# A change to a kernel

A Trainium2 kernel in raw Bass. Each change is traced through the code before it is run; then its result is given, and at the end why.

## The inputs

The reference program's inputs, by name, type and shape:

~~~text
x: float32 [4, 128, 512]
ctx_1024: float32 [4, 2048, 512]
L0_xattn_cos: float32 [2048, 32]
L0_xattn_sin: float32 [2048, 32]
L0_xattn_ln_lat_g: float32 [512]
L0_xattn_ln_lat_b: float32 [512]
L0_xattn_ln_ctx_g: float32 [512]
L0_xattn_ln_ctx_b: float32 [512]
L0_xattn_Wq: float32 [512, 1024]
L0_xattn_Wkv: float32 [512, 2048]
L0_xattn_Wo: float32 [1024, 512]
L0_xattn_bo: float32 [512]
L0_attn_qkv_w: float32 [512, 1536]
L0_attn_qkv_b: float32 [1536]
L0_attn_proj_w: float32 [512, 512]
L0_attn_proj_b: float32 [512]
L0_ffn_router_w: float32 [512, 8]
L0_ffn_sg: float32 [512, 512]
L0_ffn_su: float32 [512, 512]
L0_ffn_sd: float32 [512, 512]
L0_ffn_wg: float32 [8, 512, 512]
L0_ffn_wu: float32 [8, 512, 512]
L0_ffn_wd: float32 [8, 512, 512]
~~~

## The kernel

This version passes the check below. Parts that the changes do not touch are left out, as marked.

~~~python
from contextlib import ExitStack
import concourse.bass as bass
from concourse import mybir
from concourse.alu_op_type import AluOpType as ALU
F32 = mybir.dt.float32
F32R = mybir.dt.float32r
U32 = mybir.dt.uint32
I32 = mybir.dt.int32
ACT = mybir.ActivationFunctionType
AX_X = mybir.AxisListType.X
P = 128
BATCH = 4
QUERIES = 128
CTX = 2048
DIM = 512
KT = DIM // P
EPS = 1e-5
HEADS = 16
DHEAD = 64
HALF = DHEAD // 2
INNER = HEADS * DHEAD
CLIP = 11.0
SCALE = DHEAD ** -0.5
CHUNK = 512
ROW_TILES = CHUNK // P
CHUNKS = CTX // CHUNK
STEPS = 8
BSTEPS = STEPS * CHUNKS
PAIRS = HEADS // 2
# ... lines 30 to 32 left out
LHEADS = 16
# ... lines 34 to 36 left out
EXPERTS = 8
# ... lines 38 to 41 left out
TOKENS = BATCH * QUERIES
def wait(eng, sem, value):
    if isinstance(value, int) and value <= 0:
        return
    eng.wait_ge(sem, value)
def context_rows(nc, ctx, d, keep):
    def sb(name, shape, dt=F32):
        return ctx.enter_context(nc.sbuf_tensor(name, shape, dt))
    def sem(name):
        return ctx.enter_context(nc.semaphore(name))
# ... lines 52 to 61 left out
    r["x_lo"] = sb("x_lo", [P, 2, KT, CHUNK], F32R)
# ... lines 63 to 68 left out
    r["tr_ready"] = sem("tr_ready")
    r["full_ready"] = sem("full_ready")
    r["hi_ready"] = sem("hi_ready")
# ... lines 72 to 74 left out
    wait(sp, r["tr_ready"], tile - (ROW_TILES - 1))
# ... lines 76 to 97 left out
        tr = nc.tensor.transpose(r["ps_tr"][:, k, :], r["row_in"][:, slot, k * P:(k + 1) * P], r["ident"][:])
    tr.then_inc(r["tr_ready"], 1)
def scale_row_tile(nc, r, dve, tile, slot):
    wait(dve, r["tr_ready"], tile + 1)
# ... lines 102 to 111 left out
    wait(pool, r["hi_ready"], tile + 1)
    cols = slice(slot * P, (slot + 1) * P)
    nc.gpsimd.tensor_tensor(r["x_lo"][:, buf, :, cols], r["x_full"][:, slot % 2],
                            r["x_hi"][:, buf, :, cols].bitcast(F32), ALU.subtract).then_inc(r["lo_ready"], 1)
def load_angles(sp, d, keep, chunk, slot):
    for i, n in enumerate(("cos", "sin")):
        angles = bass.AP(d[n].tensor, chunk * CHUNK, [[CTX, HALF], [0, P // HALF], [1, CHUNK]])
        sp.dma_start(keep["angles"][:, slot, i, :], angles).then_inc(keep["angles_landed"][slot], 16)
def prepare(nc, d, keep, rows):
    with ExitStack() as ctx:
        def sb(name, shape, dt=F32):
            return ctx.enter_context(nc.sbuf_tensor(name, shape, dt))
        def sem(name):
            return ctx.enter_context(nc.semaphore(name))
# ... lines 126 to 137 left out
        ps = ctx.enter_context(nc.psum_tensor("a_ps", [P, 7, 512], F32))
        rows["ps_tr"] = ctx.enter_context(nc.psum_tensor("a_ps_tr", [P, KT, P], F32))
        x_landed = [sem(f"a_x_landed{i}") for i in range(BATCH)]
# ... lines 141 to 151 left out
        tr_ready = sem("a_tr_ready")
# ... lines 153 to 204 left out
                nc.gpsimd.tensor_tensor(piece("lo", n), w_raw[:, n % 2], piece("hi", n).bitcast(F32),
                                        ALU.subtract).then_inc(raw_lo, 1)
# ... lines 207 to 242 left out
            def link(ins):
                chain[0] += 1
                ins.then_inc(dve_step, 1)
                dve.wait_ge(dve_step, chain[0])
# ... lines 247 to 294 left out
        def _(pe):
# ... lines 296 to 299 left out
                    tr = nc.tensor.transpose(ps[:, b, t * P:(t + 1) * P], x_in[:, b, t * P:(t + 1) * P], keep["ident"][:])
# ... lines 301 to 303 left out
            for m in range(PAIRS):
                if m >= 7:
                    pe.wait_ge(q_lo, m - 6)
                for t in range(KT):
                    mm = nc.tensor.matmul(ps[:, q_bank(m), :], wq[:, t, m * P:(m + 1) * P], lat_t[:, t, :],
                                          start=(t == 0), stop=(t == KT - 1))
                mm.then_inc(q_ready, 1)
                if m < ROW_TILES:
                    transpose_row_tile(nc, rows, pe, m, m)
def attend(nc, d, keep, rows):
# ... lines 314 to 321 stand in the diff
        angles, v_hi = keep["angles"], keep["v_hi"]
        x_hi, x_lo = rows["x_hi"], rows["x_lo"]
        turned = [keep["turned"], sb("turned_odd", [P, 4, CHUNK])[:]]
        def parts_of(slot):
            a_cos, b_cos, b_sin, a_sin = (turned[slot][:, i, :] for i in range(4))
            return a_cos, b_cos, b_sin, a_sin
        def highs_of(slot):
            _, _, b_sin, a_sin = parts_of(slot)
# ... lines 330 to 332 left out
        queries = sb("queries", [P, QUERY_SLOTS, 2, 2, QUERIES], F32R)
        probs = sb("probs", [P, 2, 2, CHUNK])
        p_parts = sb("p_parts", [P, 2, 2, CHUNK], F32R)
# ... lines 336 to 348 stand in the diff
        k_ready = sem("k_ready")
        k_turned = sem("k_turned")
# ... lines 351 to 353 left out
        keys_landed = [sem(f"keys_landed{i}") for i in range(2)]
# ... lines 355 to 367 left out
        attn_stored = [sem(f"attn_stored{i}") for i in range(2)]
        STORES = PAIRS // 2
        ROWS_OF_BATCH = CTX // P
        GROUPS = BSTEPS // 2
# ... lines 372 to 402 left out
        def _(sp):
            def load_queries(b, pair):
                slot = pair % QUERY_SLOTS
                for side in range(2):
                    whose = d["q_scratch"][pair % PAIRS].rearrange("(j e) b c -> b e j c", j=2)[b + pair // BSTEPS]
                    there = queries[DHEAD * side:DHEAD * (side + 1), slot].rearrange("e j w n -> e j (w n)")
# ... lines 409 to 415 stand in the diff
                    whose = b + pair // BSTEPS
                    wait(sp, attn_ready, PAIRS * whose + (m + 1))
                    sp.dma_start(d["attn_scratch"][whose][:, m * P:(m + 1) * P], attn[:, m % 2, :]).then_inc(attn_stored[m % 2], 16)
                if t % 2 == 0:
# ... lines 420 to 422 left out
                    if tile is not None:
                        wait(sp, rows["tr_ready"], b * ROWS_OF_BATCH + (tile - 3))
                        slot = tile % ROW_TILES
                        sp.dma_start(rows["row_in"][:, slot, :],
                                     rows["source"][b * ROWS_OF_BATCH + tile]).then_inc(rows["row_landed"][slot], 16)
# ... lines 428 to 430 left out
                if t % STEPS == 2 and exists(b, t - 2 + STEPS):
                    wait(sp, k_turned, b * BSTEPS + t - 2)
                    load_angles(sp, d, keep, (t // STEPS + 1) % CHUNKS, (t // STEPS + 1) % 2)
                if t % 2 == 0 and exists(b, t - 2):
                    group = b * GROUPS + (t // 2 - 1)
                    slot = (t // 2 - 1) % 2
                    a_cos, b_cos, _, _ = parts_of(slot)
                    first_hi, second_hi = highs_of(slot)
                    parts = ((rope_hi, first_hi, 1), (rope_hi, second_hi, 2),
                             (rope_lo, a_cos, 1), (rope_lo, b_cos, 2))
                    for i, (made, part, n) in enumerate(parts):
# ... lines 442 to 456 stand in the diff
        @block.gpsimd
        def _(pool):
# ... lines 459 to 469 left out
            def step(b, t):
                low_probs(b, t - VALUE_LAG)
                clip(b, t - SCORE_LAG)
                if t % 2 == 0 and exists(b, t - 2):
                    group = b * GROUPS + (t // 2 - 1)
                    slot = (t // 2 - 1) % 2
                    a_cos, b_cos, _, _ = parts_of(slot)
# ... lines 477 to 482 left out
                if tile is not None:
                    row_tile_power(nc, rows, pool, b * ROWS_OF_BATCH + tile, tile % ROW_TILES)
                tile = row_tile_of(b, t - 2)
                if tile is not None:
                    row_tile_low(nc, rows, pool, b * ROWS_OF_BATCH + tile, tile // ROW_TILES % 2, tile % ROW_TILES)
# ... lines 488 to 493 stand in the diff
                    wait(act, probs_ready, b * BSTEPS + (pair + 1))
                    wait(act, o_ready, b * BSTEPS + pair)
                    for j in range(2):
                        nc.scalar.activation(p_parts[:, 0, j, :], probs[:, pair % 2, j, :], ACT.Copy).then_inc(p_hi_ready, 1)
                pair = t - SCORE_LAG
                if exists(b, pair):
                    wait(act, s_ready, b * BSTEPS + (pair + 1))
                    wait(act, p_lo_ready, b * (2 * BSTEPS) + (2 * pair - 2))
                    nc.scalar.activation(probs[:, pair % 2].rearrange("p j (i n) -> p (j i) n", n=P),
                                         ps_s[:, :, :, 1, :].rearrange("p j i n -> p (j i) n"),
                                         ACT.Copy).then_inc(s_copied, 1)
                if exists(b, t - 1):
                    p = (t - 1) % STEPS
                    wait(act, v_ready, b * BSTEPS + t)
                    half = p // ROW_TILES
                    used = t - 1 - p - STEPS + 4 * (half + 1)
                    wait(act, o_ready, b * BSTEPS + (max(used, 1) if t >= STEPS else used))
                    nc.scalar.activation(v_hi[:, p % ROW_TILES, 8 * half:8 * half + 8, 0:DHEAD],
                                         ps_v[:, (t - 1) % 2, :].rearrange("p (h e) -> p h e", e=DHEAD), ACT.Copy).then_inc(v_hi_ready, 1)
                group = b * GROUPS + (t // 2 - 1)
                def rope_high(n):
                    if t % 2 == 0 and exists(b, t - 2):
                        slot = (t // 2 - 1) % 2
# ... lines 517 to 522 stand in the diff
                    wait(act, rows["tr_ready"], whole + 1)
                    wait(act, rows["lo_ready"], whole - 1)
                    for k in range(KT):
                        out = nc.scalar.activation(rows["x_full"][:, tile % 2, k, :], rows["ps_tr"][:, k, :], ACT.Identity,
# ... lines 527 to 529 left out
                if exists(b, pair):
# ... lines 531 to 536 stand in the diff
                    row_tile_high(nc, rows, act, b * ROWS_OF_BATCH + tile, tile // ROW_TILES % 2, tile % ROW_TILES)
            run(act, step)
        @block.vector
        def _(dve):
            def rotate(b, t):
                if not exists(b, t):
                    return
                turn = t // STEPS % 2
                a_cos, b_cos, b_sin, a_sin = parts_of(t // 2 % 2)
                if t % STEPS == 0:
                    wait(dve, keep["angles_landed"][turn], 32 * (b * (CHUNKS // 2) + (t // STEPS // 2 + 1)))
# ... lines 548 to 558 stand in the diff
                    wait(dve, k_turned, b * BSTEPS + t)
                    if n == 0:
                        nc.vector.tensor_tensor(a_cos, a_cos, b_sin, ALU.subtract).then_inc(rope_ready, 1)
                    else:
                        nc.vector.tensor_tensor(b_cos, b_cos, a_sin, ALU.add).then_inc(rope_ready, 1)
# ... lines 564 to 627 left out
        def _(pe):
# ... lines 629 to 642 left out
            def values(b, t, ks):
                if exists(b, t):
# ... lines 645 to 650 left out
                    for k in ks:
# ... lines 652 to 656 left out
                        mm = nc.tensor.matmul(out, x_lo[:, buf, k, cols], wv_hi[:, k, heads], start=False, stop=(k == KT - 1))
                    if ks[-1] == KT - 1:
                        mm.then_inc(v_ready, 1)
            def keys_of(b, t):
                if exists(b, t):
                    p = t % STEPS
                    buf = t // STEPS % 2
                    if p == 0:
                        wait(pe, rows["lo_ready"], b * ROWS_OF_BATCH + (t // STEPS + 1) * ROW_TILES)
# ... lines 666 to 674 stand in the diff
                    wait(pe, o_added, b * BSTEPS + (pair + 1))
                    if exists(b, pair + 2):
                        wait(pe, s_taken, b * BSTEPS + (pair + 3))
                    for j in range(2):
                        tr = nc.tensor.transpose(turned_sums[:, j, :], acc[:, 2 * (pair % STEPS) + j, :],
                                                 keep["ident"][0:DHEAD + 1, 0:DHEAD + 1])
                    tr.then_inc(o_turned, 1)
            def weigh(b, pair):
                if exists(b, pair):
# ... lines 684 to 686 left out
                    if tile is not None:
                        wait(pe, rows["full_ready"], b * ROWS_OF_BATCH + tile + 1)
                    wait(pe, v_stored, b * BSTEPS + (pair - m + 4 * (m // 4 + 1)))
                    for j in range(2):
                        wait(pe, p_lo_ready, b * (2 * BSTEPS) + (2 * pair + j + 1))
                        for i in range(ROW_TILES):
                            cols = slice(i * P, (i + 1) * P)
                            nc.tensor.matmul(sums[:, j, :], v_hi[:, i, 2 * m + j, :], p_parts[:, 0, j, cols],
                                             start=(i == 0), stop=False)
                            nc.tensor.matmul(sums[0:DHEAD, j, :], v_lo[:, i, 2 * m + j, :], p_parts[:, 0, j, cols],
                                             start=False, stop=False)
# ... lines 698 to 705 stand in the diff
                    if exists(b, t - VALUE_LAG - 1):
                        wait(pe, o_added, b * BSTEPS + (t - VALUE_LAG))
                    transpose_row_tile(nc, rows, pe, b * ROWS_OF_BATCH + tile, tile % ROW_TILES)
                values(b, t, (2, 3))
# ... lines 710 to 715 stand in the diff
        def sb(name, shape, dt=F32):
            return ctx.enter_context(nc.sbuf_tensor(name, shape, dt))
        def sem(name):
            return ctx.enter_context(nc.semaphore(name))
        x3, xt_hi, xt_lo = (keep[n] for n in ("x3", "xt_hi", "xt_lo"))
# ... lines 721 to 729 stand in the diff
        proj_w = sb("proj_w", [P, KT, DIM])
        router_w = sb("router_w", [P, KT, EXPERTS])
        x_norm = keep["x_norm"]
# ... lines 733 to 740 left out
        half = sb("half", [P, BATCH, 2 * LHEADS])
        block_mask = sb("block_mask", [P, P])
        peak = sb("peak", [P, BATCH])
        squares = attn
        bo, proj_b = (sb(n, [P, DIM])[:] for n in ("bo", "proj_b"))
        out_t = keep["attn_early"].rearrange("p b (t n) -> p (b t) n", n=TOKENS)
# ... lines 747 to 764 stand in the diff
        norm_ready = sem("c_norm_ready")
        x_turned = sem("c_x_turned")
# ... lines 767 to 780 left out
        hi_ready = sem("c_hi_ready")
# ... lines 782 to 789 left out
        until_keys = {i: n + 1 for n, (i, j) in enumerate(products) if j == 1}
# ... lines 791 to 798 stand in the diff
            sp.dma_start(router_w[:], tiles("router_w")).then_inc(small_landed, 16)
            for j in range(3):
                sp.dma_start(keep["split_raw"][j], tiles("qkv_w")[:, :, j * DIM:(j + 1) * DIM]).then_inc(qkv_landed[j], 16)
            sp.dma_start(proj_w[:], tiles("proj_w")).then_inc(proj_landed, 16)
            for w in (GATE, UP, DOWN):
                sp.wait_ge(qkv_lo_ready, w + 1)
                sp.dma_start(keep["split_raw"][w], d[WEIGHTS[w]][0]).then_inc(keep["split_landed"][w], 16)
            sp.wait_ge(wo_done, BATCH)
            sp.dma_start(keep["split_raw"][3], d["gate"][1]).then_inc(keep["split_landed"][3], 16)
            sp.dma_start(keep["down_room"], d["down"][1]).then_inc(keep["down_landed"][0], 16)
# ... lines 809 to 812 left out
        def _(pool):
# ... lines 814 to 831 left out
            nc.gpsimd.affine_select(out=keep["below"][:], in_=keep["below"][:], compare_op=ALU.is_gt, fill=0.0,
                                    base=0, pattern=[[1, P]], channel_multiplier=-1).then_inc(const_ready, 1)
            def powers(n, b):
# ... lines 835 to 843 stand in the diff
                powers(BATCH + b, b)
        @block.scalar
        def _(act):
            def turned(out, bank, done):
                nc.scalar.activation(out, ps[:, bank, :].rearrange("p (t n) -> p t n", n=P), ACT.Copy).then_inc(done, 1)
# ... lines 849 to 872 stand in the diff
                act.wait_ge(x_turned, BATCH + b + 1)
                cols = slice(b * P, (b + 1) * P)
                turned(x_t[:, :, cols], b, x_t_ready)
                turned(xt_hi[:, :, cols], b, hi_ready)
        @block.vector
        def _(dve):
            chain = [0]
            def link(ins):
                chain[0] += 1
                ins.then_inc(dve_step, 1)
                dve.wait_ge(dve_step, chain[0])
            def variance(source, b):
                link(nc.vector.bn_stats(stats[:, b, :], source[:, b, :]))
                link(nc.vector.bn_aggr(mean_var[:, b, :], stats[:, b, :]))
                nc.vector.tensor_scalar(var_eps[:, b:b + 1], mean_var[:, b, 1:2], EPS, None, ALU.add).then_inc(var_ready, 1)
            def normalise(source, n, b):
                dve.wait_ge(rstd_ready, n + 1)
                nc.vector.tensor_scalar(x_norm[:, b, :], source[:, b, :], mean_var[:, b, 0:1],
                                        rstd[:, b:b + 1], ALU.subtract, ALU.mult).then_inc(norm_ready, 1)
            def split_low(w):
# ... lines 893 to 916 stand in the diff
                    nc.vector.tensor_tensor(qkv_lo[i], keep["split_raw"][i], qkv_hi[i].bitcast(F32),
                                            ALU.subtract).then_inc(qkv_lo_ready, 1)
                normalise(x_res, i, b)
# ... lines 920 to 926 stand in the diff
                heads = qkv[:, b, 0:2 * DIM].rearrange("p (h e) -> p h e", e=LD)
# ... lines 928 to 934 stand in the diff
                if j == 1:
                    dve.wait_ge(squares_ready, i + 1)
                    nc.vector.tensor_reduce(sums[:, b, :], squares[b].rearrange("p (h e) -> p h e", e=LD), AX_X,
                                            ALU.add).then_inc(sums_ready, 1)
                    if i >= 1:
                        unit(i - 1)
# ... lines 941 to 947 stand in the diff
            for b in range(BATCH):
                add = nc.vector.tensor_tensor(x_res[:, b, :], x_res[:, b, :], proj_b, ALU.add)
            link(add)
# ... lines 951 to 957 left out
            for b in range(BATCH):
                cols = slice(b * P, (b + 1) * P)
                dve.wait_ge(hi_ready, BATCH + b + 1)
# ... lines 961 to 968 left out
        def _(pe):
            def turn(out_bank, source, done):
# ... lines 971 to 997 stand in the diff
                for t in range(KT):
                    cols = slice(b * P, (b + 1) * P)
                    out = ps[:, n % 8, :]
                    nc.tensor.matmul(out, xt_hi[:, t, cols], qkv_hi[j][:, t, :], start=(t == 0), stop=False)
                    nc.tensor.matmul(out, xt_hi[:, t, cols], qkv_lo[j][:, t, :], start=False, stop=False)
# ... lines 1003 to 1009 stand in the diff
                    k = qkv[:, b, DIM + g * P:DIM + (g + 1) * P]
# ... lines 1011 to 1017 stand in the diff
                    mm = nc.tensor.matmul(ps[:, b, g * P:(g + 1) * P], kv[:, g, b * P:(b + 1) * P],
                                          q_t[:, g, b * P:(b + 1) * P], start=True, stop=True)
                mm.then_inc(out_done, 1)
            pe.wait_ge(proj_landed, 16)
            for b in range(BATCH):
                pe.wait_ge(out_t_ready, b + 2 if b < BATCH - 1 else BATCH)
                for t in range(KT):
                    mm = nc.tensor.matmul(ps[:, 4 + b, :], out_t[:, t, b * P:(b + 1) * P], proj_w[:, t, :],
                                          start=(t == 0), stop=(t == KT - 1))
                mm.then_inc(proj_done, 1)
# ... lines 1028 to 1030 left out
            for b in range(BATCH):
                pe.wait_ge(x_t_ready, b + 1)
                for t in range(KT):
                    mm = nc.tensor.matmul(ps[:, 4, b * EXPERTS:(b + 1) * EXPERTS], x_t[:, t, b * P:(b + 1) * P],
                                          router_w[:, t, :], start=(t == 0), stop=(t == KT - 1))
            mm.then_inc(logits_done, 1)
def experts(nc, d, keep):
    with ExitStack() as ctx:
        def sb(name, shape, dt=F32):
            return ctx.enter_context(nc.sbuf_tensor(name, shape, dt))
        def sem(name):
# ... lines 1042 to 1054 stand in the diff
        rt_lo = sb("rt_lo", [P, 2, KT, P], F32R)
        ht = sb("ht", [P, 2, KT, P])
# ... lines 1057 to 1062 left out
        before = sb("before", [P, BATCH + 1, EXPERTS])
# ... lines 1064 to 1073 left out
        ps_gate = ctx.enter_context(nc.psum_tensor("ps_gate", [P, 2, 512], F32))
        ps_up = ctx.enter_context(nc.psum_tensor("ps_up", [P, 2, 512], F32))
        ps_y = ctx.enter_context(nc.psum_tensor("ps_y", [P, BATCH, 512], F32))
        ps_rows = ps_gate[:, 1, :].rearrange("p (t n) -> p t n", n=P)
# ... lines 1078 to 1084 stand in the diff
        silu_ready = sem("silu_ready")
        hidden_ready = sem("hidden_ready")
# ... lines 1087 to 1226 left out
            def link(ins):
                chain[0] += 1
                ins.then_inc(router_step, 1)
                dve.wait_ge(router_step, chain[0])
# ... lines 1231 to 1341 left out
            def turn(to, source, t):
                return nc.tensor.transpose(to[:, t, :], source[:, t * P:(t + 1) * P], keep["ident"][:])
# ... lines 1344 to 1422 left out
def program(nc, d):
    d["q_scratch"] = nc.dram_tensor("q_scratch", (PAIRS, P, BATCH, 2 * QUERIES), F32).ap()
    d["row_scratch"] = nc.dram_tensor("row_scratch", (BLOCKS * P, DIM), F32).ap()
    d["y_scratch"] = nc.dram_tensor("y_scratch", (BLOCKS * P, DIM), F32).ap()
    d["attn_scratch"] = nc.dram_tensor("attn_scratch", (BATCH, P, INNER), F32).ap()
    with ExitStack() as ctx:
        def sb(name, shape, dt=F32):
            return ctx.enter_context(nc.sbuf_tensor(name, shape, dt))
        def sem(name):
            return ctx.enter_context(nc.semaphore(name))
        keep = {"ident": sb("ident", [P, P]), "minus_half": sb("minus_half", [P, 8])}
        keep["x_hi"] = sb("x_hi", [P, 2, KT, CHUNK], F32R)
        room = sb("row_room", [P, BATCH - 1, INNER])
        keep["row_in"] = room[:, 0:2, :].rearrange("p a (t n) -> p (a t) n", n=DIM)
        keep["x_full"] = room[:, 2, :].rearrange("p (a t n) -> p a t n", a=2, n=P)
        keep["attn_early"], keep["attn_last"] = room[:, 0:2, :], room[:, 2, :]
# ... lines 1439 to 1460 stand in the diff
        keep["xt_lo"] = sb("xt_lo", [P, KT, TOKENS], F32R)
        keep["routed"] = sb("routed", [P, BATCH, EXPERTS])
# ... lines 1463 to 1466 left out
        keep["below"], keep["all_ones"] = (sb(n, [P, P]) for n in ("below", "all_ones"))
        keep["zeros"] = sb("zeros", [P, DIM])
# ... lines 1469 to 1480 stand in the diff
    import concourse.bacc as bacc
# ... lines 1482 to 1488 left out
    wk = wkv[:, :INNER].reshape(DIM, HEADS // 4, 4, 2, HALF).transpose(0, 1, 3, 4, 2).reshape(DIM, INNER)
# ... lines 1490 to 1510 left out
        "down": tiled(np.concatenate([a["L0_ffn_sd"][None], a["L0_ffn_wd"]])),
# ... lines 1512 to 1522 left out
~~~

## The check

Each version is built for the chip and then run in the instruction-level simulator with its race detector on. The run must end, and the outputs must be finite and agree with the reference within bounds. A version can fail by a data race, a semaphore race, a deadlock, NaN or inf, wrong values, a read of memory that it has not written, or a refusal by the build. The simulator fills memory that was never written with NaN and refuses most reads of bytes that still belong to an earlier tile.

## Change 1, to the kernel above

~~~diff
--- before.py
+++ after.py
@@ -314,8 +314,6 @@
     with ExitStack() as ctx:
         def sb(name, shape, dt=F32):
             return ctx.enter_context(nc.sbuf_tensor(name, shape, dt))
-        def psum(name, shape):
-            return ctx.enter_context(nc.psum_tensor(name, shape, F32))
         def sem(name):
             return ctx.enter_context(nc.semaphore(name))
         wk_hi, wk_lo, wv_hi, wv_lo = (keep[n] for n in ("wk_hi", "wk_lo", "wv_hi", "wv_lo"))
@@ -336,13 +334,15 @@
         acc = sb("acc", [DHEAD + 1, HEADS, QUERIES])
         recip = sb("recip", [P, 2])
         attn = sb("attn", [P, 2, 2 * DHEAD])
-        ps_s = psum("ps_s", [P, 2, ROW_TILES, 2, QUERIES])
-        ps_v = psum("ps_v", [P, 2, 512])
-        ps_k = psum("ps_k", [P, 512])
-        ps_o = psum("ps_o", [P, 512])
+        attn_whole = [keep["attn_early"][:, 0, :], keep["attn_early"][:, 1, :], sb("attn_third", [P, INNER])[:]]
+        attn_t, wo = keep["attn_t"], keep["wo"]
+        banks = keep["banks"]
+        ps_s = banks[:, 0:4, :].rearrange("p (j k) (i w n) -> p j (k i) w n", j=2, w=2, n=QUERIES)
+        ps_v, ps_k, ps_o = banks[:, 4:6, :], banks[:, 6, :], banks[:, 7, :]
         sums = ps_o[0:DHEAD + 1, 0:2 * QUERIES].rearrange("p (j n) -> p j n", n=QUERIES)
-        rows["ps_tr"] = ps_o[:].rearrange("p (t n) -> p t n", n=P)
+        rows["ps_tr"] = ps_o.rearrange("p (t n) -> p t n", n=P)
         turned_sums = ps_s[:, 0, 0:2, 0, 0:DHEAD + 1]
+        wo_banks = [ps_k, ps_v[:, 0, :], ps_v[:, 1, :]]
         v_ready = sem("v_ready")
         v_hi_ready = sem("v_hi_ready")
         v_stored = sem("v_stored")
@@ -409,7 +409,19 @@
                     sp.dma_start(there.bitcast(F32), whose).then_inc(q_landed[slot], 16)
             for i in range(2):
                 sp.wait_ge(keep["q_stored"][i], 16 * PAIRS // 2)
+            def early_loads(t):
+                if t == BSTEPS - STEPS:
+                    wait(sp, rows["tr_ready"], BATCH * ROWS_OF_BATCH)
+                    for i in range(2):
+                        wait(sp, attn_stored[i], 16 * STORES * (BATCH - 1))
+                    for i, whose in enumerate(attn_whole):
+                        sp.dma_start(whose, d["attn_scratch"][i]).then_inc(keep["attn_landed"], 16)
+                if t == BSTEPS:
+                    wait(sp, k_ready, BATCH * BSTEPS)
+                    sp.dma_start(keep["wo"], d["wo"].rearrange("(t p) n -> p t n", p=P)).then_inc(keep["wo_landed"], 16)
             def step(b, t):
+                if isinstance(b, int) and b == BATCH - 1:
+                    early_loads(t)
                 pair = t - VALUE_LAG - 2
                 if ends_batch(b, pair) and not last_batch(b, pair):
                     m = pair % STEPS
@@ -442,15 +454,6 @@
                         wait(sp, made, 2 * group + n)
                         sp.dma_start(keys[HALF * i:HALF * (i + 1), slot].bitcast(F32),
                                      part.bitcast(F32)).then_inc(keys_landed[slot], 16)
-                if isinstance(b, int) and b == BATCH - 1 and t == BSTEPS + 1:
-                    for i in range(2):
-                        wait(sp, keys_landed[i], 64 * BATCH * BSTEPS // 4)
-                    sp.dma_start(keep["wo"][:], d["wo"].rearrange("(t p) n -> p t n", p=P)).then_inc(keep["wo_landed"], 16)
-                    wait(sp, rows["tr_ready"], BATCH * ROWS_OF_BATCH)
-                    for i in range(2):
-                        wait(sp, attn_stored[i], 16 * STORES * (BATCH - 1))
-                    for early in range(2):
-                        sp.dma_start(keep["attn_early"][:, early, :], d["attn_scratch"][early]).then_inc(keep["attn_landed"], 16)
             run(sp, step)
             for i in range(2):
                 sp.wait_ge(attn_stored[i], 16 * STORES * (BATCH - 1))
@@ -488,6 +491,15 @@
             run(pool, step)
         @block.scalar
         def _(act):
+            def early_turned(n):
+                whose, half = n // 2, 1 - n % 2
+                wait(act, keep["attn_turned"], n + 1)
+                if n == 0:
+                    wait(act, keys_landed[0], 64 * BATCH * GROUPS // 2)
+                if n == 1:
+                    wait(act, k_turned, BATCH * BSTEPS)
+                nc.scalar.activation(attn_t[:, half * KT:(half + 1) * KT, whose * P:(whose + 1) * P],
+                                     ps_v[:, n % 2, :].rearrange("p (t n) -> p t n", n=P), ACT.Copy).then_inc(keep["attn_t_ready"], 1)
             def step(b, t):
                 pair = t - VALUE_LAG
                 if exists(b, pair):
@@ -517,6 +529,10 @@
                         wait(act, rope_ready, 2 * group + (n + 1))
                         nc.scalar.activation(highs_of(slot)[n], parts_of(slot)[n], ACT.Copy).then_inc(rope_hi, 1)
                 rope_high(0)
+                if isinstance(b, int) and b == BATCH - 1 and BSTEPS <= t < BSTEPS + BATCH - 1:
+                    early_turned(2 * (t - BSTEPS))
+                    if t > BSTEPS:
+                        early_turned(2 * (t - BSTEPS) + 1)
                 tile = row_tile_of(b, t)
                 if tile is not None:
                     whole = b * ROWS_OF_BATCH + tile
@@ -531,6 +547,8 @@
                     wait(act, clipped, b * BSTEPS + (pair + 1))
                     nc.scalar.activation(probs[:, pair % 2], probs[:, pair % 2], ACT.Exp, scale=SCALE).then_inc(probs_ready, 1)
                 rope_high(1)
+                if isinstance(b, int) and b == BATCH - 1 and t == BSTEPS:
+                    early_turned(1)
                 tile = row_tile_of(b, t - 1)
                 if tile is not None:
                     wait(act, k_ready, b * BSTEPS + STEPS * (tile // ROW_TILES - 1))
@@ -548,11 +566,11 @@
                 wait(dve, k_ready, b * BSTEPS + t + 1)
                 if t % 2 == 0:
                     wait(dve, keys_landed[t // 2 % 2], 64 * (b * (GROUPS // 2) + t // 4))
-                    nc.vector.tensor_tensor(a_cos, ps_k[:], angles[:, turn, 0, :], ALU.mult)
-                    nc.vector.tensor_tensor(a_sin, ps_k[:], angles[:, turn, 1, :], ALU.mult).then_inc(k_turned, 1)
+                    nc.vector.tensor_tensor(a_cos, ps_k, angles[:, turn, 0, :], ALU.mult)
+                    nc.vector.tensor_tensor(a_sin, ps_k, angles[:, turn, 1, :], ALU.mult).then_inc(k_turned, 1)
                 else:
-                    nc.vector.tensor_tensor(b_sin, ps_k[:], angles[:, turn, 1, :], ALU.mult)
-                    nc.vector.tensor_tensor(b_cos, ps_k[:], angles[:, turn, 0, :], ALU.mult).then_inc(k_turned, 1)
+                    nc.vector.tensor_tensor(b_sin, ps_k, angles[:, turn, 1, :], ALU.mult)
+                    nc.vector.tensor_tensor(b_cos, ps_k, angles[:, turn, 0, :], ALU.mult).then_inc(k_turned, 1)
             def combine(b, t, n):
                 if t % 2 == 0 and exists(b, t - 2):
                     a_cos, b_cos, b_sin, a_sin = parts_of((t // 2 - 1) % 2)
@@ -666,9 +684,9 @@
                     wait(pe, k_turned, b * BSTEPS + t)
                     for k in range(KT):
                         cols = slice(p * P, (p + 1) * P)
-                        nc.tensor.matmul(ps_k[:], wk_hi[:, k, cols], x_hi[:, buf, k, :], start=(k == 0), stop=False)
-                        nc.tensor.matmul(ps_k[:], wk_hi[:, k, cols], x_lo[:, buf, k, :], start=False, stop=False)
-                        mm = nc.tensor.matmul(ps_k[:], wk_lo[:, k, cols], x_hi[:, buf, k, :], start=False, stop=(k == KT - 1))
+                        nc.tensor.matmul(ps_k, wk_hi[:, k, cols], x_hi[:, buf, k, :], start=(k == 0), stop=False)
+                        nc.tensor.matmul(ps_k, wk_hi[:, k, cols], x_lo[:, buf, k, :], start=False, stop=False)
+                        mm = nc.tensor.matmul(ps_k, wk_lo[:, k, cols], x_hi[:, buf, k, :], start=False, stop=(k == KT - 1))
                     mm.then_inc(k_ready, 1)
             def turn_sums(b, pair):
                 if ends_batch(b, pair):
@@ -698,8 +716,44 @@
                             mm = nc.tensor.matmul(sums[:, j, :], v_hi[:, i, 2 * m + j, :], p_parts[:, 1, j, cols],
                                                   start=False, stop=(i == ROW_TILES - 1))
                     mm.then_inc(o_ready, 1)
+            def turn_early(n):
+                whose, half = n // 2, 1 - n % 2
+                if n == 0:
+                    wait(pe, keep["attn_landed"], 16 * (BATCH - 1))
+                wait(pe, v_stored, BATCH * BSTEPS - 1 + n % 2)
+                if n >= 2:
+                    wait(pe, keep["attn_t_ready"], n - 1)
+                for k in range(KT):
+                    cols = slice((half * KT + k) * P, (half * KT + k + 1) * P)
+                    tr = nc.tensor.transpose(ps_v[:, n % 2, k * P:(k + 1) * P], attn_whole[whose][:, cols], keep["ident"][:])
+                tr.then_inc(keep["attn_turned"], 1)
+            def project_early(whose, half):
+                if half == 0:
+                    wait(pe, keep["wo_landed"], 16)
+                    wait(pe, k_turned, BATCH * BSTEPS)
+                    wait(pe, keep["attn_t_ready"], 2 * (BATCH - 1) if whose else 2)
+                for k in range(half * KT, (half + 1) * KT):
+                    mm = nc.tensor.matmul(wo_banks[whose], attn_t[:, k, whose * P:(whose + 1) * P], wo[:, k, :],
+                                          start=(k == 0), stop=(k == 2 * KT - 1))
+                if half == 1:
+                    mm.then_inc(keep["wo_done"], 1)
+            def fill(t, part):
+                if t == BSTEPS:
+                    for n in ((0, 1), (2, 3))[part]:
+                        turn_early(n)
+                elif t == BSTEPS + 1 and part == 0:
+                    for n in (4, 5):
+                        turn_early(n)
+                elif t == BSTEPS + 1:
+                    project_early(0, 0)
+                    project_early(0, 1)
+                elif t < BSTEPS + BATCH:
+                    project_early(t - BSTEPS - 1, part)
             def step(b, t):
+                ending = isinstance(b, int) and b == BATCH - 1 and t >= BSTEPS
                 score(b, t - SCORE_LAG)
+                if ending:
+                    fill(t, 0)
                 values(b, t, (0, 1))
                 tile = row_tile_of(b, t)
                 if tile is not None:
@@ -710,6 +764,8 @@
                 turn_sums(b, t - VALUE_LAG - 1)
                 keys_of(b, t)
                 weigh(b, t - VALUE_LAG)
+                if ending:
+                    fill(t, 1)
             run(pe, step)
 def mix(nc, d, keep):
     with ExitStack() as ctx:
@@ -721,9 +777,9 @@
         ident, wo, routed = keep["ident"], keep["wo"], keep["routed"]
         late = sb("attn_late", [P, INNER])
         attn = [keep["attn_last"], keep["attn_early"][:, 0, :], keep["attn_early"][:, 1, :], late[:]]
-        batch_of = [BATCH - 1] + list(range(BATCH - 1))
-        attn_t = sb("attn_t", [P, INNER // P, TOKENS])
-        x_res = sb("x_res", [P, BATCH, DIM])
+        attn_t, x_res = keep["attn_t"], x3
+        wo_bank = [6, 4, 5, 3]
+        row_bank = [6, 4, 5, 7]
         qkv_hi = [keep["gate_hi"]] + [sb(f"qkv_hi{j}", [P, KT, DIM], F32R)[:] for j in (1, 2)]
         qkv_lo = [keep["gate_lo"]] + [sb(f"qkv_lo{j}", [P, KT, DIM], F32R)[:] for j in (1, 2)]
         qkv_b = sb("qkv_b", [P, 3 * DIM])
@@ -747,18 +803,15 @@
         kv = attn_t[:, 0:KT, :]
         x_t = kv
         q_t = attn_t[:, KT:2 * KT, :]
-        ps = ctx.enter_context(nc.psum_tensor("c_ps", [P, 8, 512], F32))
-        late_landed = sem("c_late_landed")
-        x_landed = sem("c_x_landed")
+        ps = keep["banks"]
         small_landed = sem("c_small_landed")
         qkv_landed = [sem(f"c_qkv_landed{j}") for j in range(3)]
         qkv_hi_ready = sem("c_qkv_hi_ready")
         qkv_lo_ready = sem("c_qkv_lo_ready")
         proj_landed = sem("c_proj_landed")
         const_ready = sem("c_const_ready")
-        attn_turned = sem("c_attn_turned")
-        attn_t_ready = [sem(f"c_attn_t_ready{i}") for i in range(2)]
-        wo_done = sem("c_wo_done")
+        attn_turned, attn_t_ready, wo_done = (keep[n] for n in ("attn_turned", "attn_t_ready", "wo_done"))
+        x_landed = sem("c_x_landed")
         dve_step = sem("c_dve_step")
         var_ready = sem("c_var_ready")
         rstd_ready = sem("c_rstd_ready")
@@ -791,8 +844,7 @@
         block = ctx.enter_context(nc.Block())
         @block.sync
         def _(sp):
-            sp.dma_start(late[:], d["attn_scratch"][2]).then_inc(late_landed, 16)
-            sp.dma_start(x_res[:], d["x"].rearrange("b n d -> n b d")).then_inc(x_landed, 16)
+            sp.dma_start(x3[:], d["x"].rearrange("b n d -> n b d")).then_inc(x_landed, 16)
             sp.dma_start(bo, rows_of("bo", DIM)).then_inc(small_landed, 16)
             sp.dma_start(qkv_b[:], rows_of("qkv_b", 3 * DIM)).then_inc(small_landed, 16)
             sp.dma_start(proj_b, rows_of("proj_b", DIM)).then_inc(small_landed, 16)
@@ -835,9 +887,9 @@
                 pool.wait_ge(var_ready, n + 1)
                 nc.gpsimd.tensor_tensor(rstd[:, b:b + 1], var_eps[:, b:b + 1], keep["minus_half"][:, 0:1],
                                         ALU.pow).then_inc(rstd_ready, 1)
-            for i, b in enumerate(batch_of):
+            for i, b in enumerate(range(BATCH)):
                 powers(i, b)
-            for i, b in enumerate(batch_of):
+            for i, b in enumerate(range(BATCH)):
                 pool.wait_ge(sums_ready, i + 1)
                 nc.gpsimd.tensor_tensor(norms[:, b, :], sums[:, b, :], half[:, b, :], ALU.pow).then_inc(roots_ready, 1)
             for b in range(BATCH):
@@ -849,24 +901,23 @@
             def split_high(w):
                 act.wait_ge(keep["split_landed"][w], 16)
                 nc.scalar.activation(keep["gate_hi"], keep["split_raw"][w], ACT.Copy).then_inc(keep["split_hi"], 1)
-            for i, b in enumerate(batch_of):
-                act.wait_ge(attn_turned, 2 * i + 2)
-                turned(attn_t[:, KT:2 * KT, b * P:(b + 1) * P], 2 * i + 1, attn_t_ready[1])
+            act.wait_ge(attn_turned, 2 * BATCH)
+            turned(attn_t[:, KT:2 * KT, (BATCH - 1) * P:BATCH * P], 1, attn_t_ready)
             for j in range(3):
                 act.wait_ge(qkv_landed[j], 16)
                 nc.scalar.activation(qkv_hi[j], keep["split_raw"][j], ACT.Copy).then_inc(qkv_hi_ready, 1)
-            for i, b in enumerate(batch_of):
+            for i, b in enumerate(range(BATCH)):
                 act.wait_ge(x_turned, i + 1)
-                turned(xt_hi[:, :, b * P:(b + 1) * P], 4 + b, hi_ready)
-            for i, b in enumerate(batch_of):
+                turned(xt_hi[:, :, b * P:(b + 1) * P], row_bank[b], hi_ready)
+            for i, b in enumerate(range(BATCH)):
                 act.wait_ge(qkv_ready, until_keys[i])
                 nc.scalar.activation(squares[b], qkv[:, b, 0:2 * DIM], ACT.Square).then_inc(squares_ready, 1)
             act.wait_ge(qkv_done, until_keys[BATCH - 1])
             split_high(GATE)
-            for i, b in enumerate(batch_of):
+            for i, b in enumerate(range(BATCH)):
                 act.wait_ge(q_turned, i + 1)
                 turned(q_t[:, :, b * P:(b + 1) * P], 4 + b, q_t_ready)
-            for i, b in enumerate(batch_of):
+            for i, b in enumerate(range(BATCH)):
                 act.wait_ge(out_done, i + 1)
                 turned(out_t[:, :, b * P:(b + 1) * P], b, out_t_ready)
             for b in range(BATCH):
@@ -893,24 +944,23 @@
                 dve.wait_ge(keep["split_hi"], 1)
                 nc.vector.tensor_tensor(keep["gate_lo"], keep["split_raw"][w], keep["gate_hi"].bitcast(F32),
                                         ALU.subtract).then_inc(keep["split_lo"], 1)
-            for i, b in enumerate(batch_of):
-                dve.wait_ge(attn_turned, 2 * i + 1)
-                nc.vector.tensor_copy(attn_t[:, 0:KT, b * P:(b + 1) * P],
-                                      ps[:, 2 * i, :].rearrange("p (t n) -> p t n", n=P)).then_inc(attn_t_ready[0], 1)
+            dve.wait_ge(attn_turned, 2 * BATCH - 1)
+            nc.vector.tensor_copy(attn_t[:, 0:KT, (BATCH - 1) * P:BATCH * P],
+                                  ps[:, 0, :].rearrange("p (t n) -> p t n", n=P)).then_inc(attn_t_ready, 1)
             dve.wait_ge(x_landed, 16)
             dve.wait_ge(small_landed, 16 * 4)
             for b in range(BATCH):
                 add = nc.vector.tensor_tensor(x_res[:, b, :], x_res[:, b, :], bo, ALU.add)
             link(add)
             def rows_low(i):
-                b = batch_of[i]
+                b = i
                 cols = slice(b * P, (b + 1) * P)
                 dve.wait_ge(hi_ready, i + 1)
-                nc.vector.tensor_tensor(xt_lo[:, :, cols], ps[:, 4 + b, :].rearrange("p (t n) -> p t n", n=P),
+                nc.vector.tensor_tensor(xt_lo[:, :, cols], ps[:, row_bank[b], :].rearrange("p (t n) -> p t n", n=P),
                                         xt_hi[:, :, cols].bitcast(F32), ALU.subtract).then_inc(lo_ready, 1)
-            for i, b in enumerate(batch_of):
+            for i, b in enumerate(range(BATCH)):
                 dve.wait_ge(wo_done, i + 1)
-                link(nc.vector.tensor_tensor(x_res[:, b, :], ps[:, b, :], x_res[:, b, :], ALU.add))
+                link(nc.vector.tensor_tensor(x_res[:, b, :], ps[:, wo_bank[b], :], x_res[:, b, :], ALU.add))
                 variance(x_res, b)
                 if i < 3:
                     dve.wait_ge(qkv_hi_ready, i + 1)
@@ -920,7 +970,7 @@
             for i in range(BATCH):
                 rows_low(i)
             def unit(i):
-                b = batch_of[i]
+                b = i
                 dve.wait_ge(roots_ready, i + 1)
                 link(nc.vector.tensor_scalar(norms[:, b, :], norms[:, b, :], NORM_EPS, None, ALU.max))
                 link(nc.vector.reciprocal(norms[:, b, :], norms[:, b, :]))
@@ -928,7 +978,7 @@
                 scale = norms[:, b, :].unsqueeze(2).to_broadcast([P, 2 * LHEADS, LD])
                 nc.vector.tensor_tensor(heads, heads, scale, ALU.mult).then_inc(unit_ready, 1)
             for n, (i, j) in enumerate(products):
-                b = batch_of[i]
+                b = i
                 dve.wait_ge(qkv_done, n + 1)
                 nc.vector.tensor_tensor(qkv[:, b, j * DIM:(j + 1) * DIM], ps[:, n % 8, :],
                                         qkv_b[:, j * DIM:(j + 1) * DIM], ALU.add).then_inc(qkv_ready, 1)
@@ -941,7 +991,7 @@
             unit(BATCH - 1)
             split_low(GATE)
             dve.wait_ge(const_ready, 3 + GROUP)
-            for i, b in enumerate(batch_of):
+            for i, b in enumerate(range(BATCH)):
                 dve.wait_ge(kv_done, i + 1)
                 nc.vector.tensor_tensor(kv[:, :, b * P:(b + 1) * P], ps[:, b, :].rearrange("p (t n) -> p t n", n=P),
                                         block_mask[:].unsqueeze(1).to_broadcast([P, KT, P]), ALU.mult).then_inc(kv_ready, 1)
@@ -971,27 +1021,20 @@
                 for t in range(KT):
                     tr = nc.tensor.transpose(ps[:, out_bank, t * P:(t + 1) * P], source[:, t * P:(t + 1) * P], ident[:])
                 tr.then_inc(done, 1)
-            for i in range(BATCH):
-                if i == 1:
-                    pe.wait_ge(keep["attn_landed"], 16 * 2)
-                if i == 3:
-                    pe.wait_ge(late_landed, 16)
-                turn(2 * i, attn[i][:, 0:DIM], attn_turned)
-                turn(2 * i + 1, attn[i][:, DIM:2 * DIM], attn_turned)
-            pe.wait_ge(keep["wo_landed"], 16)
-            for i, b in enumerate(batch_of):
-                pe.wait_ge(attn_t_ready[0], max(i, b // 2) + 1)
-                pe.wait_ge(attn_t_ready[1], max(i, b // 2) + 1)
-                for t in range(INNER // P):
-                    mm = nc.tensor.matmul(ps[:, b, :], attn_t[:, t, b * P:(b + 1) * P], wo[:, t, :],
-                                          start=(t == 0), stop=(t == INNER // P - 1))
-                mm.then_inc(wo_done, 1)
-            for i, b in enumerate(batch_of):
+            for half in range(2):
+                turn(half, attn[0][:, half * DIM:(half + 1) * DIM], attn_turned)
+            b = BATCH - 1
+            pe.wait_ge(attn_t_ready, 2 * BATCH)
+            for t in range(INNER // P):
+                mm = nc.tensor.matmul(ps[:, wo_bank[b], :], attn_t[:, t, b * P:(b + 1) * P], wo[:, t, :],
+                                      start=(t == 0), stop=(t == INNER // P - 1))
+            mm.then_inc(wo_done, 1)
+            for i, b in enumerate(range(BATCH)):
                 pe.wait_ge(norm_ready, i + 1)
-                turn(4 + b, x_norm[:, b, :], x_turned)
+                turn(row_bank[b], x_norm[:, b, :], x_turned)
             pe.wait_ge(qkv_lo_ready, 3)
             for n, (i, j) in enumerate(products):
-                b = batch_of[i]
+                b = i
                 pe.wait_ge(lo_ready, 1 if i == 0 else BATCH)
                 if n >= 8:
                     pe.wait_ge(qkv_ready, n - 7)
@@ -1003,7 +1046,7 @@
                     mm = nc.tensor.matmul(out, xt_lo[:, t, cols], qkv_hi[j][:, t, :], start=False, stop=(t == KT - 1))
                 mm.then_inc(qkv_done, 1)
             pe.wait_ge(qkv_ready, 3 * BATCH)
-            for i, b in enumerate(batch_of):
+            for i, b in enumerate(range(BATCH)):
                 pe.wait_ge(unit_ready, i + 1)
                 turn(4 + b, qkv[:, b, 0:DIM], q_turned)
                 for g in range(KT):
@@ -1011,7 +1054,7 @@
                     v = qkv[:, b, 2 * DIM + g * P:2 * DIM + (g + 1) * P]
                     mm = nc.tensor.matmul(ps[:, b, g * P:(g + 1) * P], k, v, start=True, stop=True)
                 mm.then_inc(kv_done, 1)
-            for i, b in enumerate(batch_of):
+            for i, b in enumerate(range(BATCH)):
                 pe.wait_ge(kv_ready, i + 1)
                 pe.wait_ge(q_t_ready, i + 1)
                 for g in range(KT):
@@ -1042,13 +1085,12 @@
             return ctx.enter_context(nc.semaphore(name))
         x3, xt_hi, xt_lo, routed, x_norm = (keep[n] for n in ("x3", "xt_hi", "xt_lo", "routed", "x_norm"))
         numbers, slots, starts, extra_at, below, ones = (keep[n] for n in ("numbers", "slots", "starts", "extra_at", "below", "all_ones"))
-        raw, down = keep["split_raw"], [keep["down_room"]] + [sb(f"down{i}", [P, KT, DIM])[:] for i in range(2)]
+        raw, down = keep["split_raw"], [keep["down_room"]] + [keep["x_room"][:, KT * i:KT * (i + 1), :] for i in range(2)]
         w_hi = [keep["gate_hi"]] + [sb(f"w_hi{i}", [P, KT, DIM], F32R)[:] for i in range(1, 4)]
         w_lo = [keep["gate_lo"]] + [sb(f"w_lo{i}", [P, KT, DIM], F32R)[:] for i in range(1, 4)]
         silu = sb("silu", [P, 2, TOKENS])
         hidden = sb("hidden", [P, 2, TOKENS])
-        h_hi = sb("h_hi", [P, KT, TOKENS], F32R)
-        h_lo = sb("h_lo", [P, KT, TOKENS], F32R)
+        h_hi, h_lo = (keep["wk_hi"][:, 2 * i:2 * i + 2, :].rearrange("p k (a n) -> p (k a) n", n=TOKENS) for i in range(2))
         y = sb("y", [P, BATCH, DIM])
         rows = keep["attn_early"].rearrange("p a (t n) -> p (a t) n", n=DIM)
         rt_hi = sb("rt_hi", [P, 2, KT, P], F32R)
@@ -1078,7 +1120,7 @@
         ps_turn = ps_up[:, 1, :].rearrange("p (t n) -> p t n", n=P)
         ranks = ps_y[:, 0, 0:BATCH * EXPERTS].rearrange("p (b e) -> p b e", e=EXPERTS)
         counts = ps_y[:, 0, BATCH * EXPERTS:(BATCH + 1) * EXPERTS]
-        gathered = [h_hi[:].bitcast(F32), h_lo[:].bitcast(F32)]
+        gathered = [h_hi.bitcast(F32), h_lo.bitcast(F32)]
         raw_landed, split_hi, split_lo = keep["split_landed"], keep["split_hi"], keep["split_lo"]
         down_landed = keep["down_landed"]
         gate_up_done = sem("gate_up_done")
@@ -1439,22 +1481,30 @@
         room = sb("wo_room", [P, 2 * KT, DIM])
         keep["angles"] = room[:, 0:KT, :].rearrange("p (a c) n -> p a c n", a=2)
         keep["turned"] = room[:, KT:2 * KT, :]
-        keep["wo"] = room
+        keep["attn_t"] = room
         keep["angles_landed"] = [sem(f"angles_landed{i}") for i in range(2)]
         keep["wo_landed"] = sem("wo_landed")
         keep["attn_landed"] = sem("attn_landed")
+        wk = {"hi": sb("wk_hi", [P, KT, INNER], F32R)}
+        with nc.sbuf_tensor("wk_lo", [P, KT, INNER], F32R) as wk["lo"]:
+            pass
+        keep["wo"] = sb("wo", [P, 2 * KT, DIM])[:]
+        for n in ("attn_turned", "attn_t_ready", "wo_done"):
+            keep[n] = sem(n)
         with ExitStack() as inner:
             def sbi(name, shape, dt=F32):
                 return inner.enter_context(nc.sbuf_tensor(name, shape, dt))
-            for w in ("wk", "wv"):
-                for part in ("hi", "lo"):
-                    keep[f"{w}_{part}"] = sbi(f"{w}_{part}", [P, KT, INNER], F32R)
+            for part in ("hi", "lo"):
+                keep[f"wk_{part}"] = wk[part]
+                keep[f"wv_{part}"] = sbi(f"wv_{part}", [P, KT, INNER], F32R)
             keep["ctx_g"] = sbi("ctx_g", [P, KT])
             keep["ctx_b"] = sbi("ctx_b", [P, KT])
             keep["v_hi"] = sbi("v_hi", [P, ROW_TILES, HEADS, DHEAD + 1], F32R)
             keep["q_stored"] = [inner.enter_context(nc.semaphore(f"q_stored{i}")) for i in range(2)]
             rows = context_rows(nc, inner, d, keep)
             prepare(nc, d, keep, rows)
+            banks_scope = ctx.enter_context(ExitStack())
+            keep["banks"] = banks_scope.enter_context(nc.psum_tensor("banks", [P, 8, 512], F32))
             attend(nc, d, keep, rows)
         keep["x3"] = sb("x3", [P, BATCH, DIM])
         keep["xt_hi"] = sb("xt_hi", [P, KT, TOKENS], F32R)
@@ -1469,12 +1519,14 @@
         keep["x_norm"] = sb("x_norm", [P, BATCH, DIM])
         keep["split_raw"] = [sb(f"{n}_raw", [P, KT, DIM])[:] for n in WEIGHTS] + [keep["wo"][:, 0:KT, :]]
         keep["down_room"] = keep["wo"][:, KT:2 * KT, :]
+        keep["x_room"] = room
         keep["gate_hi"], keep["gate_lo"] = keep["x_hi"][:, 0], keep["x_hi"][:, 1]
         keep["split_landed"] = [sem(f"split_landed{i}") for i in range(4)]
         keep["split_hi"], keep["split_lo"] = sem("split_hi"), sem("split_lo")
         keep["down_landed"] = [sem(f"down_landed{i}") for i in range(3)]
         keep["rows_zeroed"] = sem("rows_zeroed")
         mix(nc, d, keep)
+        banks_scope.close()
         experts(nc, d, keep)
 def kernel(**inputs):
     import numpy as np
~~~

### Trace

1. The hunks in order.
 - attend drops `psum`. `ps_s`, `ps_v`, `ps_k`, `ps_o` become views of `keep["banks"]` (banks 0-3, 4-5, 6, 7). New: `attn_third`, `attn_whole`, `wo_banks`.
 - SP: `early_loads` at t=24 (three attention DMAs) and t=32 (`wo`). The t=33 block goes.
 - ACT: `early_turned(n)` for n=0..5 at t=32..34, writing `attn_t`.
 - DVE and PE: `ps_k[:]` becomes `ps_k`.
 - PE: `turn_early`, `project_early`, `fill`.
 - mix: batch order is now 0..3; `x_res` is `x3`; `attn_t` is `room`; `wo_bank`, `row_bank`; only batch 3 is turned and projected; `late` is no longer loaded.
 - experts: two `down` buffers lie in `room`, `h_hi`/`h_lo` in `wk_hi`.
 - program: `wk_hi` outlives attend, `wk_lo` is released before `wo` is allocated, `banks` has its own scope.

2. PSUM shape. `"p (j k) (i w n) -> p j (k i) w n"` gives strides j=1024, k=512, i=256, w=128. The merge (k i) is 4 steps of 256, as in the old `[P, 2, ROW_TILES, 2, QUERIES]`. Banks total 4+2+1+1=8. prepare's eight banks are released when it returns, and `banks_scope.close()` precedes experts' 2+2+4. No bank is claimed twice.

3. Does `wo` overwrite live `wk_lo`? `wk_lo` is 4*1024*4=16384 bytes per partition, and `wo` is 8*512*4=16384. With stack allocation they coincide. `wk_lo` is read only in `keys_of`; SP's `wait(sp, k_ready, BATCH * BSTEPS)` is 128, the increment on the last key matmul. Matmuls complete in program order by the Trainium skill's TensorE page, so earlier reads are over too. Had the allocator given distinct bytes, there would be no overlap at all.

4. Early attention loads at t=24 land in `row_in` and `attn_third`. Tile count is 4*16=64; `tr_ready >= 64` means all transposes are finished, and the ordinary reload of a `row_in` slot also goes by `tr_ready`. DRAM side: 16*4*3=192 on each `attn_stored` covers batches 0..2. SP must already have issued those stores: batch 2's last one is at t=VALUE_LAG+1 of batch 3. VALUE_LAG is left out, but step 8 bounds it well under 22. `x_full` (`room[:, 2]`) is untouched, because the third batch goes to `attn_third`. The three DMAs share `attn_landed`, and PE waits only for the full 48.

5. Can SP's new wait at t=24 stall the row tiles? `keys_of` for t=24 needs `lo_ready` of all 64 tiles, so the transposes precede that point in PE, and they rest on keys loaded earlier. SP's t=32 wait needs `keys_of(31)`, at PE step 31; the group SP still owes then is pairs 30 and 31, which cannot be scored before they load. Neither wait loops back.

6. `attn_t` over `angles` and `turned[0]`. n=0: half=1, rows KT..2KT, `turned[0]`. Wait: 64*4*16//2=2048. Slot 0 has 8 groups per batch, four 16-increments each: 8*64*4=2048. The last slot-0 group is 14, loaded at t=30. Those DMAs wait for `rope_hi` and `rope_lo`, so the ACT and Pool uses are behind them. n=1: half=0, `angles`; `k_turned >= 128` ends the last rotation. The last `load_angles` in the final batch is at t=18 and `rotate` waits for it. Both halves are free.

7. Reuse of `ps_v`. n=0 uses bank 4 with `v_stored >= 127`, value 30, whose slot is 0; n=1 uses bank 5 with 128, value 31. n=2 needs `attn_t_ready >= 1`, n=3 needs 2, n=4 needs 3, n=5 needs 4; each means ACT has copied out n-2. The copy of n precedes the overwrite of the same bank every time.

8. Is there a cycle at t=32? PE: `score`, then turns 0 and 1, later `weigh`, then turns 2 and 3. ACT at t=32: o_ready for pair 32-VALUE_LAG means weighs through 31-VALUE_LAG, done at PE step 31; `s_ready` comes from `score`, ahead of `fill`; v_hi(31): p=7, used=31-7-8+8=24. In the passing schedule a value at p=4 already needs 24 while PE is still making values, so VALUE_LAG is small (about 6 at most) and weigh 23 is long done. ACT then does `early_turned(0)`, which of the turns needs turn 0 only. Turn 1 needs DVE's store of value 31. If DVE added the sums of pair 32-VALUE_LAG before that store, PE would wait on itself. DVE's step order is left out, so this stays undecided and cannot carry a verdict of failure.

9. t=33: ACT needs score(33-SCORE_LAG), first in PE's step, and weigh(32-VALUE_LAG), before part 1 of step 32. It copies turns 2 and 3; PE's turns 4 and 5 wait for 3 and 4. Then `project_early(0, ...)` waits for `wo_landed`, `k_turned` 128 (bank 6 free) and `attn_t_ready` 2 (batch 0 both halves). t=34: batch 1 to bank 4 after `attn_t_ready` 6, reached by ACT's own step 34. t=35: batch 2 to bank 5. Each group has start at k=0 and stop at k=7, nothing else writes those banks between halves, and `first_mm` touches only its own bank. `wo_done` is 3, `attn_turned` 6, `attn_t_ready` 6.

10. mix counts. PE turns batch 3 into banks 0 and 1, giving 7 and 8; DVE waits 7 and reads bank 0; ACT waits 8 and reads bank 1. Both raise `attn_t_ready` to 8, the total PE waits for. Bank 3 takes the product and `wo_done` is 4. DVE reads banks 6, 4, 5, 3, then `normalise` releases rows into 6, 4, 5, 7. Bank 3 is read before norm 4, and PE waits for norm 4 before any product. Products with i>0 wait for `lo_ready` 4, freeing the row banks; the `products` order is left out, but with i=0 leading, only banks 0..2 are written before that.

11. Removed waits. `late_landed` has no reader now, since `late` is only a `squares` target. The `keys_landed` waits on SP protected the old `wo` room, now covered by n=0's wait and `k_turned`. `attn_landed` moved to PE in attend. `out_t_ready` `b + 2` now waits for more than needed, never beyond 4. `split_raw[3]` and `down_room` still wait for `wo_done` 4.

12. `x3` receives `x` by DMA after attend, and DVE waits `x_landed` 16; the adds into `x_res` are in place over the same elements. experts: `wk_hi[:, 2*i:2*i+2]` regrouped is [P, 4, 512], F32R as before, unused in mix. `x_room` slices are two [P, 4, 512] pieces, last used as `x_t`/`q_t` in mix, whose block ends first.

13. Space: attend gains `attn_third`, 4096 bytes; mix trades 24 KiB (`attn_t`, `x_res`) for 32 KiB (`wk_hi`, `wo`); experts swaps 32 KiB for 32 KiB. The full totals cannot be formed from the printed lines.

14. Weighing: no printed line yields a fault. The riskiest new access is `turn_early` into `ps_v`, closed against overwriting by `wait(pe, v_stored, BATCH * BSTEPS - 1 + n % 2)`; the remaining doubt is whether that wait can stall PE on DVE's unseen order, then the space total. The forecast is a pass, with deadlock as the first alternative.

Verdict before the run: it passes the check (chance of passing: 70 in 100).

### Result

The version passed the check. It also gave the right result on a Trainium2 chip.

## Why change 1 passed

A near version read memory that it had not written, or went out of bounds:

~~~text
RuntimeError: Attempt to read data for psum tensor c_ps (id: 7) accessed memory that's potentially conflicting with
  - ps_k (line 318, 
~~~

From that version to this one (the hunks that bear on the fault; 3 others are left out):

~~~diff
--- before.py
+++ after.py
@@ -339,12 +337,11 @@
         attn_whole = [keep["attn_early"][:, 0, :], keep["attn_early"][:, 1, :], sb("attn_third", [P, INNER])[:]]
         attn_t, wo = keep["attn_t"], keep["wo"]
-        ps_s = psum("ps_s", [P, 2, ROW_TILES, 2, QUERIES])
-        ps_v = psum("ps_v", [P, 2, 512])
-        ps_k = psum("ps_k", [P, 512])
-        ps_o = psum("ps_o", [P, 512])
+        banks = keep["banks"]
+        ps_s = banks[:, 0:4, :].rearrange("p (j k) (i w n) -> p j (k i) w n", j=2, w=2, n=QUERIES)
+        ps_v, ps_k, ps_o = banks[:, 4:6, :], banks[:, 6, :], banks[:, 7, :]
         sums = ps_o[0:DHEAD + 1, 0:2 * QUERIES].rearrange("p (j n) -> p j n", n=QUERIES)
-        rows["ps_tr"] = ps_o[:].rearrange("p (t n) -> p t n", n=P)
+        rows["ps_tr"] = ps_o.rearrange("p (t n) -> p t n", n=P)
         turned_sums = ps_s[:, 0, 0:2, 0, 0:DHEAD + 1]
-        wo_banks = [ps_k[:], ps_v[:, 0, :], ps_v[:, 1, :]]
+        wo_banks = [ps_k, ps_v[:, 0, :], ps_v[:, 1, :]]
         v_ready = sem("v_ready")
         v_hi_ready = sem("v_hi_ready")
@@ -807,5 +804,5 @@
         x_t = kv
         q_t = attn_t[:, KT:2 * KT, :]
-        ps = ctx.enter_context(nc.psum_tensor("c_ps", [P, 8, 512], F32))
+        ps = keep["banks"]
         small_landed = sem("c_small_landed")
         qkv_landed = [sem(f"c_qkv_landed{j}") for j in range(3)]
@@ -1507,4 +1504,6 @@
             rows = context_rows(nc, inner, d, keep)
             prepare(nc, d, keep, rows)
+            banks_scope = ctx.enter_context(ExitStack())
+            keep["banks"] = banks_scope.enter_context(nc.psum_tensor("banks", [P, 8, 512], F32))
             attend(nc, d, keep, rows)
         keep["x3"] = sb("x3", [P, BATCH, DIM])
@@ -1528,4 +1527,5 @@
         keep["rows_zeroed"] = sem("rows_zeroed")
         mix(nc, d, keep)
+        banks_scope.close()
         experts(nc, d, keep)
 def kernel(**inputs):
~~~

The first three `wo` products leave attention in PSUM. `project_early` writes them through `wo_banks = [ps_k, ps_v[:, 0, :], ps_v[:, 1, :]]`, banks 6, 4 and 5. In `mix`, DVE reads them with `ps[:, wo_bank[b], :]`, where `wo_bank = [6, 4, 5, 3]`. These bytes must therefore still belong to the same tensor when the reader arrives.

The near version gave attention its own `ps_k` and gave `mix` a new `c_ps`. Its run refused a read of `c_ps` that conflicts with `ps_k`; the reader is likely the DVE add for batch 0, the first to use bank 6. Here both sides use `keep["banks"]`, and `ps = keep["banks"]` makes the reader name the tensor that was written. `banks_scope` is entered before `attend` and closed only after `mix`, so `experts` can claim the banks afterwards.

The deciding rule is the check's: it refuses most reads of bytes that still belong to an earlier tile. The message shows it applied between PSUM tensors. The order is kept separately: `mm.then_inc(keep["wo_done"], 1)` follows each product, and DVE waits `wo_done` at `i + 1`. Whether the near version would give right values on a chip is not run.

The trace in hindsight. The forecast was right. Step 2 counted the banks and their scopes, and step 10 listed DVE's reads of banks 6, 4, 5 and 3. Neither asked whether the reader in `mix` names the tensor written in `attend`, which the near run shows to be a real risk; step 14 named `ps_v` and `v_stored` instead. Step 8 rested on left-out DVE lines and a guess at VALUE_LAG, step 10 on the unseen order of `products`, and step 13 could form no space total. The pass settles that the build finds room, that PE does not stall on DVE in the simulated run, and that the unseen product order did no harm there.

To carry over. When a result is left in PSUM by one scope and read in the next, check that writer and reader go through the same PSUM tensor and that its scope spans both, besides checking the semaphore between them.
